# A change to a kernel

A Trainium2 kernel in Tile. Each change is traced through the code before it is run; then its result is given, and at the end why.

## The inputs

The reference program's inputs, by name, type and shape:

~~~text
x: float32 [8, 2048, 256]
adj: int32 [2048, 2048]
L0_gnn_Wq: float32 [256, 256]
L0_gnn_bq: float32 [256]
L0_gnn_Wk: float32 [256, 256]
L0_gnn_bk: float32 [256]
L0_gnn_Wv: float32 [256, 256]
L0_gnn_bv: float32 [256]
L0_gnn_Wo: float32 [256, 256]
L0_gnn_bo: float32 [256]
L0_gnn_gamma: float32 [256]
L0_gnn_beta: float32 [256]
L1_gnn_W: float32 [256, 256]
L1_gnn_a: float32 [128]
~~~

## The kernel

This version passes the check below.

~~~python
from contextlib import ExitStack
import concourse.bass as bass
import concourse.tile as tile
from concourse import mybir
from concourse.masks import make_identity
from concourse._compat import with_exitstack
F32 = mybir.dt.float32
BF16 = mybir.dt.bfloat16
I32 = mybir.dt.int32
FP8 = mybir.dt.float8e5
AF = mybir.ActivationFunctionType
ALU = mybir.AluOpType
PSUM = bass.MemoryType.PSUM
P = 128
EPS = 1e-5
GONE = -float(2**53)
NEG_MAX = -3.0e38
EDGE = 80.0
FULL = 57344.0
def bcast(ap, axis, n):
    ap = ap.unsqueeze(axis)
    shape = list(ap.shape)
    shape[axis] = n
    return ap.broadcast_to(shape)
def mean_rstd(nc, small, mv, n, tag):
    rstd = small.tile([P, n], F32, tag=tag, name=tag)
    nc.vector.tensor_scalar(rstd, mv[:, :, 1], EPS, None, ALU.add)
    nc.scalar.activation(rstd, rstd, AF.Sqrt)
    nc.vector.reciprocal(rstd, rstd)
    return rstd
def row_stats(nc, small, mv, row):
    st = small.tile([P, 6], F32, tag="st", name="st")
    nc.vector.bn_stats(st, row)
    nc.vector.bn_aggr(mv, st)
@with_exitstack
def layers(
    ctx, tc, x, adj, Wq, bq, Wk, bk, Wv, bv, Wo, bo, gamma, beta, W, a, x1, out, ident, dram, verdict
):
    nc = tc.nc
    B, N, F = x.shape
    H = 4
    DH = F // H
    QB = 512
    HALF = 2 * QB
    NQB = N // QB
    NKT = N // P
    NCH = N // 256
    NT = QB // P
    FC = F // P
    const = ctx.enter_context(tc.tile_pool(name="const_l", bufs=1))
    big = ctx.enter_context(tc.tile_pool(name="big", bufs=2))
    small = ctx.enter_context(tc.tile_pool(name="small", bufs=2))
    psum = ctx.enter_context(tc.tile_pool(name="psum", bufs=1, space=PSUM))
    ctx.enter_context(tc.manual_schedule())
    rest, used = [], [0]
    def pair(dtype=F32):
        n = QB if dtype == F32 else 2 * QB
        return psum.tile([P, 2, n], dtype, tag="big", name="big", bufs=3)
    def aux(dtype=F32):
        used[0] += 1
        return rest[0][:, 1, :] if rest else pair(dtype)[:, 0, :]
    def heads_tile(name, tag, bufs=2):
        return big.tile([P, 2, QB], F32, tag=tag, name=name, bufs=bufs)
    def load(rows, blk):
        xb = big.tile([P, NT, F], F32, tag="x", name="x", bufs=3)
        nc.sync.dma_start(xb, rows[blk * QB : (blk + 1) * QB, :].rearrange("(t p) f -> p t f", p=P))
        return xb
    def ahead(rows):
        coming = load(rows, 0)
        for blk in range(NQB):
            xb = coming
            if blk + 1 < NQB:
                coming = load(rows, blk + 1)
            yield xb
    power = const.tile([P, 1], F32, tag="power", name="power")
    nc.vector.memset(power, -0.5)
    def norms():
        rstd = small.tile([P, NKT], F32, tag="rstd", name="rstd", bufs=3)
        off = small.tile([P, NKT], F32, tag="off", name="off", bufs=3)
        return rstd, off
    def roots(mv, rstd, off, of):
        nc.gpsimd.tensor_scalar(rstd[:, of], mv[:, of, 1], EPS, None, ALU.add)
        nc.gpsimd.tensor_tensor(rstd[:, of], rstd[:, of], power.broadcast_to([P, of.stop - of.start]), ALU.pow)
        nc.gpsimd.tensor_scalar(off[:, of], mv[:, of, 0], -1.0, None, ALU.mult)
        nc.gpsimd.tensor_tensor(off[:, of], off[:, of], rstd[:, of], ALU.mult)
    def normal(xb, blk, two, norm):
        rstd, off = norm
        hs = []
        for t in (2 * two, 2 * two + 1):
            n = blk * NT + t
            h = big.tile([P, F], F32, tag="h", name="h", bufs=3)
            nc.scalar.activation(
                h, xb[:, t, :], AF.Relu, scale=rstd[:, n : n + 1], bias=off[:, n : n + 1]
            )
            hs.append(h)
        return hs
    def narrow(to, lhsT, rhs, start, stop):
        for j in range(0, P, 32):
            nc.tensor.matmul(to[j : j + 32], lhsT[:, j : j + 32], rhs, start=start, stop=stop)
    def flip(to, tile):
        nc.tensor.transpose(to, tile, ident)
    def turn(hs, two, hT):
        ps = aux().rearrange("p (t c r) -> p c t r", t=2, c=FC)
        for u in range(2):
            for c in range(FC):
                flip(ps[:, c, u, :], hs[u][:, c * P : (c + 1) * P])
        nc.scalar.copy(
            hT[:, :, two * 256 : (two + 1) * 256].rearrange("p c (t r) -> p c t r", t=2), ps
        )
    def block_turned(xb, blk, norm, hT):
        hs = normal(xb, blk, 0, norm)
        yield True
        turn(hs, 0, hT)
        hs = normal(xb, blk, 1, norm)
        yield
        turn(hs, 1, hT)
        yield
    def sides(rhs, two, hT):
        ps = aux().rearrange("p (t f) -> p t f", t=2)
        for u in range(2):
            t = 2 * two + u
            for ic in range(FC):
                narrow(
                    ps[:, u, :],
                    hT[:, ic, t * P : (t + 1) * P],
                    rhs[:, ic, :],
                    start=(ic == 0),
                    stop=(ic == FC - 1),
                )
        return ps
    aside = []
    quiet = []
    here = [-3]
    def tick():
        moved = False
        for steps_of in list(quiet):
            got = next(steps_of, quiet)
            if got is quiet:
                quiet.remove(steps_of)
            moved = moved or got is not False
        return moved
    def advance():
        moved = tick()
        for steps_of in list(aside):
            got = next(steps_of, aside)
            if got is aside:
                aside.remove(steps_of)
            moved = moved or got is not False
            if got is None:
                if here[0] < 0:
                    aside.append(aside.pop(aside.index(steps_of)))
                break
        return moved
    def drain(until=lambda: False):
        while not until() and advance():
            pass
    limit = const.tile([P, NQB, NKT, QB], FP8, tag="limit", name="limit")
    below = const.tile([P, NQB, 2 * NT], I32, tag="below", name="below")
    made = []
    identb = const.tile([P, P], BF16, tag="identb", name="identb")
    nc.vector.tensor_copy(identb, ident)
    ones = const.tile([P, 32], F32, tag="ones", name="ones")
    nc.vector.memset(ones, 1.0)
    adj_in = [big.tile([P, 1024], I32, tag="kv", name="adj_in", bufs=12) for _ in range(3)]
    masks = big.tile([P, 2, 1024], BF16, tag="kv", name="masks", bufs=12)
    def make_limit(qb):
        parts = [(t, half) for t in range(NT) for half in range(2)]
        def fetch(k):
            t, half = parts[k]
            q0 = qb * QB + t * P
            raw = adj_in[(qb * len(parts) + k) % 3]
            nc.sync.dma_start(raw, adj[q0 : q0 + P, half * 1024 : (half + 1) * 1024])
            return raw
        def cast(k):
            m = masks[:, k % 2, :]
            nc.scalar.copy(m, raws[k])
            nc.vector.tensor_reduce(
                below[:, qb, k : k + 1], raws[k], mybir.AxisListType.X, ALU.min
            )
            return m
        raws = [fetch(k) for k in range(3)]
        yield True
        m = cast(0)
        yield True
        for k, (t, half) in enumerate(parts):
            if k + 3 < len(parts):
                raws.append(fetch(k + 3))
            ps = aux(BF16).rearrange("p (k q) -> p k q", q=P)
            for j in range(8):
                nc.tensor.transpose(ps[:, j, :], m[:, j * P : (j + 1) * P], identb)
            nc.vector.tensor_scalar(
                limit[:, qb, half * 8 : (half + 1) * 8, t * P : (t + 1) * P],
                ps, 0.0, 0.5, ALU.not_equal, ALU.subtract, saturate=False,
            )
            if k + 1 < len(parts):
                m = cast(k + 1)
            else:
                made.append(qb)
            yield
    def other_limits():
        for qb in range(1, NQB):
            yield from make_limit(qb)
    qkv, norm_of = {}, {}
    TURN = (1, NCH - 2, 2 * NCH - 2, 3 * NCH + 1)
    def first_of(b):
        return (b - 1) * NQB * NCH
    def block(b, blk, xb, turned, qs, ks, vs):
        def due(*slots):
            return b == 0 or here[0] >= first_of(b) + slots[blk]
        while not due(*TURN):
            yield False
        hT = big.tile([P, FC, QB], F32, tag="hT", name="hT", bufs=1)
        yield from block_turned(xb, blk, norm_of[b], hT)
        turned.append(blk)
        while b == 1 and len(made) < NQB:
            yield False
        for name in ("qkv" if blk == 2 else "kvq"):
            while not due(*{
                "k": (0, 0, 3 * NCH - 1, 3 * NCH + 1),
                "v": (0, 0, 3 * NCH + 1, 3 * NCH + 3),
                "q": (NCH - 2, 2 * NCH - 2, 3 * NCH - 2, 4 * NCH - 2),
            }[name]):
                yield False
            if name == "v":
                r = big.tile([P, NT, F], F32, tag="kv", name="v", bufs=12)
                for two in range(NT // 2):
                    nc.scalar.copy(r[:, 2 * two : 2 * two + 2, :], sides(wT["v"], two, hT))
                    if two == 1:
                        vs.append(r)
                    yield
                continue
            if name == "q":
                r = big.tile([P, FC, QB], F32, tag="q", name="qT", bufs=4)
            else:
                r = big.tile([P, FC, QB], F32, tag="kv", name="kT", bufs=12)
            for oc in range(FC):
                ps = aux()
                for ic in range(FC):
                    narrow(
                        ps,
                        wT[name][:, ic, oc * P : (oc + 1) * P],
                        hT[:, ic, :],
                        start=(ic == 0),
                        stop=(ic == FC - 1),
                    )
                nc.scalar.activation(
                    r[:, oc, :], ps, AF.Identity, bias=bcol[name][:, oc : oc + 1], scale=PART[name]
                )
                if oc == FC - 1:
                    (qs if name == "q" else ks).append(r)
                yield
    def batch(b):
        qkv[b] = ([], [], [])
        rstd, off = norm_of[b] = norms()
        mv = small.tile([P, NKT, 2], F32, tag="mv", name="mv", bufs=1)
        ready, turned = [], []
        def slot():
            n = here[0]
            while b and here[0] < n + 1:
                yield False
        def statistics():
            for blk in range(NQB):
                while (
                    here[0] < first_of(b) + TURN[blk] - 2 or len(turned) < blk
                    if b
                    else blk > len(turned) + 1
                ):
                    yield False
                xb = load(x[b], blk)
                yield True
                yield from slot()
                for t in range(NT):
                    row_stats(nc, small, mv[:, blk * NT + t, :], xb[:, t, :])
                    if b and t % 2:
                        yield True
                roots(mv, rstd, off, slice(blk * NT, (blk + 1) * NT))
                yield from slot()
                ready.append(xb)
        quiet.append(statistics())
        for blk in range(NQB):
            while len(ready) <= blk:
                yield False
            yield from block(b, blk, ready[blk], turned, *qkv[b])
    first_batch, first_limit = batch(0), make_limit(0)
    next(first_batch)
    for _ in range(2):
        next(quiet[0])
    PART = {"q": 0.5 / EDGE, "k": 1.0}
    wT = {}
    for name, w in (("q", Wq), ("k", Wk), ("v", Wv), ("o", Wo)):
        raw = big.tile([P, FC, F], F32, tag="c", name="w_raw")
        nc.sync.dma_start(raw, w.rearrange("(c p) f -> p c f", p=P))
        if name == "k":
            next(first_limit)
        if name == "o":
            got = big.tile([P, FC, F], F32, tag="c", name="w_halves")
            for oc in range(FC):
                nc.vector.tensor_copy(
                    got[:, oc, :].rearrange("p (s h d) -> p h s d", s=2, h=H),
                    raw[:, oc, :].rearrange("p (h s d) -> p h s d", s=2, h=H),
                )
            raw = got
        wT[name] = const.tile([P, FC, F], F32, tag=f"w{name}", name=f"w{name}")
        for ic in range(FC):
            ps = aux()[:, :F]
            for oc in range(FC):
                nc.tensor.transpose(
                    ps[:, oc * P : (oc + 1) * P], raw[:, oc, ic * P : (ic + 1) * P], ident
                )
            nc.scalar.copy(wT[name][:, ic, :], ps)
    bcol = {}
    for name, v in (("q", bq), ("k", bk)):
        bcol[name] = const.tile([P, FC], F32, tag=f"b{name}", name=f"b{name}")
        nc.sync.dma_start(bcol[name], v.rearrange("(c p) -> p c", p=P))
    nc.scalar.mul(bcol["q"], bcol["q"], PART["q"])
    brow = {}
    for name, v in (("o", bo), ("gamma", gamma), ("beta", beta)):
        brow[name] = const.tile([P, F], F32, tag=f"r{name}", name=f"r{name}")
        nc.sync.dma_start(brow[name], v.partition_broadcast(P))
    bv_col = small.tile([P, 2], F32, tag="bv", name="bv", bufs=1)
    for s in range(2):
        for h in range(H):
            f0 = h * DH + 32 * s
            nc.sync.dma_start(bv_col[32 * h : 32 * h + 32, s : s + 1], bv[f0 : f0 + 32].unsqueeze(1))
    spread_bv = big.tile([P, 2, P], F32, tag="h", name="spread_bv", bufs=3)
    nc.vector.tensor_copy(spread_bv, bcast(bv_col, 2, P))
    def bias():
        ps = aux()[:, :F]
        for s in range(2):
            nc.tensor.matmul(
                ps, spread_bv[:, s, :], wT["o"][:, s, :], start=(s == 0), stop=(s == 1)
            )
        nc.vector.scalar_tensor_tensor(brow["o"], ps, float(NCH), brow["o"], ALU.mult, ALU.add)
        yield
    def scores(qb, kt, hp, qs, ks):
        ps = pair()
        for hh in range(2):
            own = slice(hh * DH, (hh + 1) * DH)
            nc.tensor.matmul(
                ps[:, hh, :],
                ks[kt // NT][own, hp, (kt % NT) * P : (kt % NT + 1) * P],
                qs[qb][own, hp, :],
                start=True,
                stop=True,
            )
        e = heads_tile("E", "E", 10)
        nc.vector.scalar_tensor_tensor(
            e, ps, -0.5, bcast(limit[:, qb, kt, :], 1, 2), ALU.max, ALU.min
        )
        return e
    def exponential(e):
        nc.scalar.activation(e, e, AF.Exp, scale=0.25 * EDGE)
    def weigh(kt, part, es, vs, both, first):
        for h in range(H):
            mine = slice(h * DH + 32 * part, h * DH + 32 * part + 32)
            nc.tensor.matmul(
                both[32 * h : 32 * h + 32, part, :],
                vs[kt // NT][:, kt % NT, mine],
                es[h // 2][:, h % 2, :],
                start=first,
                stop=not first,
            )
    def add_up(es, sums):
        for h in range(H):
            nc.tensor.matmul(
                sums[32 * h : 32 * h + 32, :], ones, es[h // 2][:, h % 2, :], start=True, stop=True
            )
    def divide(sums):
        s = big.tile([P, QB], F32, tag="s", name="s", bufs=1)
        nc.scalar.copy(s, sums)
        got = small.tile([P, 16], F32, tag="sum", name="sum")
        nc.sync.dma_start(got, s[0:P:32, :].rearrange("h (j i) -> h j i", i=16))
        return got
    def spread(got):
        nc.vector.reciprocal(got, got)
        held = dram.tile([H, QB], F32, tag="inv", name="inv", bufs=3)
        nc.sync.dma_start(held.rearrange("h (j i) -> (h j) i", i=16), got)
        r = big.tile([P, QB], F32, tag="r", name="r", bufs=1)
        for h in range(H):
            nc.sync.dma_start(r[32 * h : 32 * h + 32, :], held[h, :].partition_broadcast(32))
        return r
    def accumulate(acc, both, r, first):
        to = acc if first else heads_tile("c", "c")
        for part in range(2):
            nc.vector.tensor_tensor(to[:, part, :], both[:, part, :], r, ALU.mult)
        if not first:
            nc.gpsimd.tensor_tensor(acc, acc, to, ALU.add)
    def finish(b, qb, acc):
        rstd, off = norm_of[b]
        xb = load(x[b], qb)
        n = here[0]
        while here[0] < n + 1:
            yield False
        yield True
        o = big.tile([P, NT, F], F32, tag="o", name="o")
        for t in range(NT):
            i = qb * NT + t
            nc.scalar.activation(
                o[:, t, :], xb[:, t, :], AF.Relu, scale=rstd[:, i : i + 1], bias=off[:, i : i + 1]
            )
        nc.gpsimd.tensor_tensor(o, o, bcast(brow["o"], 1, NT), ALU.add)
        yield True
        while here[0] < n + 2:
            yield False
        mv = small.tile([P, NT, 2], F32, tag="mv2", name="mv2")
        for two in range(NT // 2):
            ps = aux().rearrange("p (t f) -> p t f", t=2)
            for u in range(2):
                t = 2 * two + u
                for part in range(2):
                    narrow(
                        ps[:, u, :],
                        acc[:, part, t * P : (t + 1) * P],
                        wT["o"][:, part, :],
                        start=(part == 0),
                        stop=(part == 1),
                    )
            mine = o[:, 2 * two : 2 * two + 2, :]
            nc.vector.tensor_tensor(mine, mine, ps, ALU.add)
        yield
        for t in range(NT):
            row_stats(nc, small, mv[:, t, :], o[:, t, :])
        rstd2 = small.tile([P, NT], F32, tag="rstd2", name="rstd2")
        off2 = small.tile([P, NT], F32, tag="off2", name="off2")
        roots(mv, rstd2, off2, slice(0, NT))
        yield True
        n = here[0]
        while here[0] < n + 1:
            yield False
        for t in range(NT):
            nc.scalar.activation(
                o[:, t, :], o[:, t, :], AF.Identity,
                scale=rstd2[:, t : t + 1], bias=off2[:, t : t + 1],
            )
            if t == 1:
                yield True
        for k in range(3):
            if k == 1:
                xb = load(x[b], qb)
            yield True
            n = here[0]
            while here[0] < n + 1:
                yield False
            more = (bcast(brow["gamma"], 1, NT), bcast(brow["beta"], 1, NT), xb)[k]
            nc.gpsimd.tensor_tensor(o, o, more, ALU.add if k else ALU.mult)
        nc.gpsimd.dma_start(
            x1[b][qb * QB : (qb + 1) * QB, :].rearrange("(t p) f -> p t f", p=P), o
        )
        yield True
        n = here[0]
        while here[0] < n + 1:
            yield False
        for t in range(NT):
            row_stats(nc, small, moments[:, b, qb * NT + t, :], o[:, t, :])
        yield True
    shared = {}
    moments = const.tile([P, B, NKT, 2], F32, tag="moments", name="moments")
    least = const.tile([P, B, H], F32, tag="least", name="least")
    spans = const.tile([P, B, 2 * H], F32, tag="spans", name="spans")
    def sources_of(W, a):
        w = const.tile([P, FC, F], F32, tag="wq", name="w")
        nc.sync.dma_start(w, W.rearrange("(c p) f -> p c f", p=P))
        a_sb = big.tile([P, 4, DH], F32, tag="h", name="a", bufs=3)[:, :2, :]
        nc.sync.dma_start(a_sb, a.rearrange("(s d) -> s d", s=2).partition_broadcast(P))
        yield True
        wa = const.tile([P, FC, 32], F32, tag="wa", name="wa")
        nc.gpsimd.memset(wa, 0.0)
        for ic in range(FC):
            for s in range(2):
                prod = big.tile([P, H, DH], F32, tag="h", name="prod", bufs=3)
                nc.gpsimd.tensor_tensor(
                    prod, w[:, ic, :].rearrange("p (h d) -> p h d", h=H), bcast(a_sb[:, s, :], 1, H), ALU.mult
                )
                yield True
                nc.vector.tensor_reduce(
                    wa[:, ic, H * s : H * s + H], prod, mybir.AxisListType.X, ALU.add
                )
        shared["w"], shared["wa"] = w, wa
    def preparation(b):
        w, wa = shared["w"], shared["wa"]
        rstd, off = norms()
        roots(moments[:, b], rstd, off, slice(0, NKT))
        norm = rstd, off
        yield True
        er = const.tile([P, NQB, P], F32, tag="wv", name="er")
        hTs = []
        for blk, xb in enumerate(ahead(x1[b])):
            if blk == 0:
                yield True
            hT = big.tile([P, FC, QB], F32, tag="kv", name="hT1", bufs=12)
            yield from block_turned(xb, blk, norm, hT)
            ps = aux()[:, :P]
            for ic in range(FC):
                for c in range(NT):
                    nc.tensor.matmul(
                        ps[32 * c : 32 * c + 32, :],
                        wa[:, ic, :],
                        hT[:, ic, c * P : (c + 1) * P],
                        start=(ic == 0),
                        stop=(ic == FC - 1),
                    )
            nc.scalar.copy(er[:, blk, :], ps)
            hTs.append(hT)
            yield
        ends = small.tile([P, 2], F32, tag="ends", name="ends")
        nc.vector.tensor_reduce(ends[:, 0:1], er, mybir.AxisListType.XY, ALU.max)
        nc.vector.tensor_reduce(ends[:, 1:2], er, mybir.AxisListType.XY, ALU.min)
        held = dram.tile([2 * H, NQB, NT, P], F32, tag=f"er{b}", name=f"er{b}")
        for c in range(NT):
            nc.sync.dma_start(held[:, :, c, :], er[32 * c : 32 * c + 2 * H, :, :])
        bounds = dram.tile([P, 2], F32, tag=f"ends{b}", name=f"ends{b}")
        nc.sync.dma_start(bounds, ends)
        gm = big.tile([P, P, 2], F32, tag="h", name="gm", bufs=3)
        nc.sync.dma_start(
            gm.rearrange("p k s -> p (k s)"), bounds.rearrange("k s -> (k s)").partition_broadcast(P)
        )
        for _ in range(3):
            yield True
        top = small.tile([P, 2 * H], F32, tag="top", name="top")
        low = small.tile([P, 2 * H], F32, tag="bottom", name="bottom")
        each = gm.rearrange("p (c k) s -> p s k c", k=32)
        nc.vector.tensor_reduce(top, each[:, 0, : 2 * H, :], mybir.AxisListType.X, ALU.max)
        nc.vector.tensor_reduce(low, each[:, 1, : 2 * H, :], mybir.AxisListType.X, ALU.min)
        off_s = small.tile([P, H], F32, tag="off_s", name="off_s")
        nc.scalar.activation(off_s, top[:, :H], AF.Copy, scale=-0.8)
        off_d = small.tile([P, H], F32, tag="off_d", name="off_d")
        nc.scalar.activation(off_d, top[:, H:], AF.Copy, scale=-1.0)
        nc.gpsimd.tensor_tensor(spans[:, b, :], top, low, ALU.subtract)
        nc.gpsimd.tensor_tensor(least[:, b, :], top[:, :H], low[:, H:], ALU.add)
        yield True
        ps = aux().rearrange("p (b k) -> p b k", k=P)
        for blk in range(NQB):
            flip(ps[:, blk, :], er[:, blk, :])
        ed = ps.rearrange("p b (c k) -> p (b c) k", k=32)[:, :, H : 2 * H]
        far = small.tile([P, NKT, H], F32, tag="far", name="far")
        nc.vector.scalar_tensor_tensor(far, ed, -0.8, bcast(off_s, 1, NKT), ALU.mult, ALU.add)
        logs = small.tile([P, NKT // 2, 2, H], F32, tag="logs", name="logs", bufs=1)
        nc.vector.tensor_tensor(
            logs.rearrange("p n s h -> p (n s) h"), ed, bcast(off_d, 1, NKT), ALU.add
        )
        yield
        quot = small.tile([P, NKT // 2, H], F32, tag="quot", name="quot")
        nc.gpsimd.tensor_tensor(quot, logs[:, :, 0, :], logs[:, :, 1, :], ALU.subtract)
        nc.scalar.activation(far, far, AF.Exp)
        share = small.tile([P, NKT // 2, 2, H], F32, tag="share", name="share")
        nc.scalar.activation(share, logs, AF.Exp)
        yield True
        nc.scalar.activation(quot, quot, AF.Exp)
        for_sums = big.tile([P, NKT // 2, H, 32], F32, tag="o", name="for_sums")
        nc.scalar.copy(for_sums, bcast(share[:, :, 1, :], 3, 32))
        yield True
        while b == 0 and here[0] < (B - 1) * NQB * NCH + 3 * NCH + 4:
            yield False
        qn = []
        flat = share.rearrange("p n s h -> p (n s) h")
        for blk in range(NQB):
            q = big.tile([P, NT, F], F32, tag="kv", name="qn", bufs=12)
            for two in range(2):
                ps = sides(w, two, hTs[blk])
                n = blk * NT + 2 * two
                nc.vector.tensor_tensor(
                    q[:, 2 * two : 2 * two + 2, :].rearrange("p t (h d) -> p (t h) d", h=H),
                    ps.rearrange("p t (h d) -> p (t h) d", h=H),
                    bcast(flat[:, n : n + 2, :].rearrange("p t h -> p (t h)"), 2, DH),
                    ALU.mult,
                )
                if two == 1:
                    qn.append(q)
                if blk == NQB - 1 and two == 1:
                    shared[b] = qn, held, off_s, far, quot, for_sums
                yield
    def fill(qb):
        while here[0] < (B - 1) * NQB * NCH + qb * NCH + NCH - 1:
            yield False
        for two in range(NKT // 2):
            mine = limit[:, qb, 2 * two : 2 * two + 2, :]
            nc.scalar.activation(mine, mine, AF.Relu, scale=2.0 * FULL, saturate=False)
            yield True
    def last_batch():
        yield from batch(B - 1)
        yield from sources_of(W, a)
        yield from preparation(0)
    steps = [(b, qb, c) for b in range(B) for qb in range(NQB) for c in range(NCH)]
    aside += [first_batch, first_limit]
    for _ in range(6):
        advance()
    aside.append(bias())
    accs = {}
    def prepared(step):
        b, qb, c = step
        drain(lambda: qb in made and b in qkv and len(qkv[b][1]) > c // 2 and len(qkv[b][0]) > qb)
        qs, ks, _ = qkv[b]
        tiles = [[scores(qb, 2 * c + k, hp, qs, ks) for hp in range(2)] for k in range(2)]
        for e in tiles[0]:
            exponential(e)
        yield tiles
        for e in tiles[1]:
            exponential(e)
        added = []
        for hp in range(2):
            both = heads_tile("add", "add")
            nc.gpsimd.tensor_tensor(both, tiles[0][hp], tiles[1][hp], ALU.add)
            added.append(both)
        yield added
    weights = {}
    for n in range(-2, len(steps)):
        here[0] = n
        if n >= 0:
            b, qb, c = steps[n]
            if n == 0:
                aside.append(other_limits())
            b1 = 1 if n == 1 else b + 2 if (qb, c) == (NQB - 1, NCH - 2) else B
            if b1 < B:
                aside.append(batch(b1) if b1 + 1 < B else last_batch())
            if b == B - 1 and c == NCH - 2:
                aside.append(fill(qb))
            drain(lambda: len(qkv[b][2]) > c // 2)
            both = psum.tile([P, 2, QB], F32, tag="both", name="both")
            def contexts(k):
                for part in range(2):
                    weigh(2 * c + k, part, weights[n][0][k], qkv[b][2], both, k == 0)
            contexts(0)
        used[0] = 0
        advance()
        coming = prepared(steps[n + 2]) if n + 2 < len(steps) else iter(())
        weights[n + 2] = [next(coming, None)]
        inside = -1 <= n < len(steps) - 1
        if inside:
            sums = pair()[:, 0, :]
            add_up(weights[n + 1][1], sums)
            got = divide(sums)
        weights[n + 2].append(next(coming, None))
        if n >= 0:
            contexts(1)
            if c == 0:
                accs[qb] = heads_tile("acc", "acc")
            accumulate(accs[qb], both, r, c == 0)
            weights.pop(n)
            if c == NCH - 1:
                quiet.append(finish(b, qb, accs[qb]))
        if inside:
            r = spread(got)
        if n < NQB * NCH or used[0] == 0 or qb == NQB - 1 or qb == 0 and c < NCH // 2:
            advance()
        else:
            tick()
    inverse_most = const.tile([P, 4 * B], F32, tag="most", name="most")
    def sources(held, hp, half):
        es = []
        for hh in range(2):
            e = big.tile([P, HALF], F32, tag="add", name="es")
            nc.sync.dma_start(
                e,
                held[2 * hp + hh, 2 * half : 2 * half + 2, :, :]
                .rearrange("b c p -> (b c p)")
                .partition_broadcast(P),
            )
            es.append(e)
        return es
    def nears(es, hp, off_s):
        got = []
        for hh in range(2):
            h = 2 * hp + hh
            near = places[hh]
            nc.scalar.activation(
                near.rearrange("p b q -> p (b q)"), es[hh], AF.Exp, scale=0.8, bias=off_s[:, h : h + 1]
            )
            got.append(near)
        return got
    def clipped(jt, hp, half, near, far):
        got = []
        for hh in range(2):
            h = 2 * hp + hh
            e = heads_tile("e", "E", 10)
            nc.vector.scalar_tensor_tensor(
                e, near[hh], far[:, jt, h : h + 1], limit[:, 2 * half : 2 * half + 2, jt, :],
                ALU.max, ALU.min,
            )
            got.append(e)
        return got
    def weigh_rows(jt, hp, es, qn, acc):
        for blk in range(2):
            for q in range(4):
                nc.tensor.matmul(
                    acc[32 * q : 32 * q + 32, blk, :],
                    qn[jt // NT][:, jt % NT, hp * P + 32 * q : hp * P + 32 * q + 32],
                    es[q // 2][:, blk, :],
                    start=(jt == 0),
                    stop=(jt == NKT - 1),
                )
    def add_up_rows(m, hp, parts, for_sums, den):
        for k, ts in enumerate(parts):
            for q in range(4):
                nc.tensor.matmul(
                    den[32 * q : 32 * q + 32, :],
                    for_sums[:, m, 2 * hp + q // 2, :],
                    ts[q // 2][:, q % 2, :],
                    start=(m == 0 and k == 0),
                    stop=(m == NKT // 2 - 1 and k + 1 == len(parts)),
                )
    def mine(to, blk, hp):
        return to[blk * QB : (blk + 1) * QB, hp * P : (hp + 1) * P].rearrange("(t p) f -> p t f", p=P)
    def ending(k, cT, dT):
        b, hp, half = passes[k]
        xs = big.tile([P, 2, NT, P], F32, tag="acc", name="xh")
        for blk in range(2):
            nc.sync.dma_start(xs[:, blk, :, :], mine(x1[b], 2 * half + blk, hp))
        yield True
        ps = aux().rearrange("p (c k) -> p c k", c=NT)
        for c in range(NT):
            flip(ps[:, c, :], dT[:, c * P : (c + 1) * P])
        r = small.tile([P, 2, NT, 2], F32, tag="inverse", name="inverse")
        nc.vector.reciprocal(r, ps.rearrange("p c (h b k) -> p b c h k", h=2, b=2)[:, :, :, :, 0])
        nc.vector.tensor_reduce(
            inverse_most[:, k : k + 1], r.rearrange("p b c h -> p (b c h)"), mybir.AxisListType.X, ALU.max
        )
        yield
        for blk in range(2):
            ps = aux().rearrange("p (t f) -> p t f", t=NT)
            for t in range(NT):
                flip(ps[:, t, :], cT[:, blk, t * P : (t + 1) * P])
            both = big.tile([P, 2, NT, P], F32, tag="c", name="z")
            z, low = both[:, 0, :, :], both[:, 1, :, :]
            nc.vector.tensor_tensor(
                z.rearrange("p t (h d) -> p (t h) d", h=2),
                ps.rearrange("p t (h d) -> p (t h) d", h=2),
                bcast(r[:, blk, :, :].rearrange("p c h -> p (c h)"), 2, DH),
                ALU.mult,
            )
            yield
            xh = xs[:, blk, :, :]
            nc.scalar.activation(low, z, AF.Relu, scale=-1.0)
            nc.scalar.activation(low, low, AF.Exp, scale=-1.0)
            nc.scalar.activation(z, z, AF.Relu)
            nc.scalar.activation(xh, xh, AF.Copy, bias=-1.0)
            yield True
            nc.gpsimd.tensor_tensor(z, z, low, ALU.add)
            nc.gpsimd.tensor_tensor(xh, xh, z, ALU.add)
            yield True
            nc.sync.dma_start(mine(out[b], 2 * half + blk, hp), xh)
    LAG = 2
    places = [pair() for _ in range(3)]
    rest.append(places[2])
    passes = [(b, hp, half) for b in range(B) for hp in range(2) for half in range(2)]
    rounds = [(k, jt) for k in range(len(passes)) for jt in range(NKT)]
    drain(lambda: 0 in shared)
    following, near = {0: sources(shared[0][1], 0, 0)}, []
    def begun(k, jt):
        b, hp, half = passes[k]
        if jt == 0:
            near[:] = nears(following.pop(k), hp, shared[b][2])
        return clipped(jt, hp, half, near, shared[b][3])
    ready = [begun(*rounds[0]), begun(*rounds[1])]
    due, ts, acc, den = [], None, None, None
    for s, (k, jt) in enumerate(rounds):
        here[0] = len(steps) + s // 4
        b, hp, half = passes[k]
        qn, held, off_s, far, quot, for_sums = shared[b]
        if s + 2 < len(rounds):
            ready.append(begun(*rounds[s + 2]))
        now = ready.pop(0)
        if jt == 0:
            acc = psum.tile([P, 2, QB], F32, tag="both", name="acc1")
            if hp == half == 0 and b + 1 < B:
                aside.append(preparation(b + 1))
        if jt == (2 if k % 4 < 3 else 8) and k + 1 < len(passes):
            b1, hp1, half1 = passes[k + 1]
            drain(lambda: b1 in shared)
            following[k + 1] = sources(shared[b1][1], hp1, half1)
        weigh_rows(jt, hp, now, qn, acc)
        if jt % 2 == 0:
            ts = []
            for hh in range(2):
                t = heads_tile("t", "q", 4)
                h = 2 * hp + hh
                nc.scalar.activation(t, now[hh], AF.Copy, scale=quot[:, jt // 2, h : h + 1])
                ts.append(t)
        elif jt + 1 < NKT:
            for hh in range(2):
                nc.gpsimd.tensor_tensor(ts[hh], ts[hh], now[hh], ALU.add)
            due.append((s + LAG, jt // 2, [ts]))
        else:
            cT = big.tile([P, 2, QB], F32, tag="hT", name="cT", bufs=1)
            for blk in range(2):
                nc.scalar.copy(cT[:, blk, :], acc[:, blk, :])
            due.append((s, jt // 2, [ts, now]))
        while due and due[0][0] <= s:
            _, m, parts = due.pop(0)
            if m == 0:
                den = rest[0][:, 0, :]
            add_up_rows(m, hp, parts, for_sums, den)
        if jt == NKT - 1:
            dT = const.tile([P, QB], F32, tag="wk", name="dT")
            nc.scalar.copy(dT, den)
            aside.insert(0, ending(k, cT, dT))
        if jt != NKT - 3:
            advance()
    drain()
    bad = small.tile([P, 4], F32, tag="bad", name="bad", bufs=1)
    worst = small.tile([P, 4], F32, tag="worst", name="worst", bufs=1)
    nc.vector.tensor_reduce(worst[:, 0:1], spans, mybir.AxisListType.XY, ALU.max)
    nc.vector.tensor_reduce(worst[:, 1:2], least, mybir.AxisListType.XY, ALU.min)
    nc.vector.tensor_reduce(worst[:, 2:3], inverse_most, mybir.AxisListType.X, ALU.max)
    lowest = small.tile([P, 1], I32, tag="lowest", name="lowest", bufs=1)
    nc.vector.tensor_reduce(lowest, below, mybir.AxisListType.XY, ALU.min)
    nc.vector.tensor_copy(worst[:, 3:4], lowest)
    for k, (bound, op) in enumerate(
        ((60.0, ALU.is_gt), (-12.0, ALU.is_lt), (1e26, ALU.is_gt), (0.0, ALU.is_lt))
    ):
        nc.vector.tensor_scalar(bad[:, k : k + 1], worst[:, k : k + 1], bound, None, op)
    ps = aux()
    nc.tensor.matmul(ps[:1, :4], ones[:, 0:1], bad, start=True, stop=True)
    total = small.tile([1, 1], F32, tag="total", name="total", bufs=1)
    nc.vector.tensor_reduce(total, ps[:1, :4], mybir.AxisListType.X, ALU.add)
    nc.vector.tensor_scalar(verdict, total, 0.0, None, ALU.is_gt)
@with_exitstack
def gat_layer(ctx, tc, x1, adj, W, a, out, ident):
    nc = tc.nc
    B, N, F = out.shape
    H = 4
    D = F // H
    BLK = 512
    NB = N // BLK
    NT = BLK // P
    NI = N // P
    FC = F // P
    const = ctx.enter_context(tc.tile_pool(name="a_const", bufs=1))
    rows = ctx.enter_context(tc.tile_pool(name="a_rows", bufs=5))
    wide = ctx.enter_context(tc.tile_pool(name="a_wide", bufs=3))
    work = ctx.enter_context(tc.tile_pool(name="a_work", bufs=2))
    small = ctx.enter_context(tc.tile_pool(name="a_small", bufs=4))
    ps_big = ctx.enter_context(tc.tile_pool(name="a_ps_big", bufs=2, space=PSUM))
    ps_pj = ctx.enter_context(tc.tile_pool(name="a_ps_pj", bufs=1, space=PSUM))
    ps_o = ctx.enter_context(tc.tile_pool(name="a_ps_o", bufs=2, space=PSUM))
    def load_x(b, blk):
        xb = rows.tile([P, NT, F], F32, tag="x", name="x")
        nc.sync.dma_start(
            xb, x1[b][blk * BLK : (blk + 1) * BLK, :].rearrange("(t p) f -> p t f", p=P)
        )
        return xb
    first = [load_x(0, blk) for blk in range(NB)]
    w_sb = const.tile([P, FC, F], F32, tag="w", name="w")
    nc.sync.dma_start(w_sb, W.rearrange("(c p) f -> p c f", p=P))
    a_src = const.tile([P, 2], F32, tag="a_src", name="a_src")
    nc.vector.memset(a_src, 0.0)
    a_col = const.tile([P, 1], F32, tag="a_col", name="a_col")
    for hh in range(2):
        own = slice(hh * D, (hh + 1) * D)
        nc.sync.dma_start(a_src[own, hh : hh + 1], a[:D].unsqueeze(1))
        nc.sync.dma_start(a_col[own, :], a[D:].unsqueeze(1))
    a_dst = const.tile([P, P], F32, tag="a_dst", name="a_dst")
    nc.vector.tensor_copy(a_dst, a_col.broadcast_to([P, P]))
    mask = []
    for i in range(NI):
        raw = wide.tile([P, N], I32, tag="wide", name="adj_in")
        nc.sync.dma_start(raw, adj[i * P : (i + 1) * P, :])
        m = const.tile([P, N], BF16, tag=f"mask{i}", name=f"mask{i}")
        nc.vector.tensor_scalar(m, raw, 0.0, GONE, ALU.is_le, ALU.mult)
        mask.append(m)
    def pj():
        return ps_pj.tile([P, 1024], F32, tag="pj", name="pj")
    def project(xb):
        mv = small.tile([P, NT, 2], F32, tag="mv", name="mv", bufs=2)
        for t in range(NT):
            row_stats(nc, small, mv[:, t, :], xb[:, t, :])
        rstd = mean_rstd(nc, small, mv, NT, "rstd")
        ps = pj().rearrange("p (c f) -> p c f", c=2)
        for t in range(NT):
            h = work.tile([P, F], F32, tag="h", name="h")
            nc.vector.tensor_scalar(h, xb[:, t, :], mv[:, t, 0:1], 0.0, ALU.subtract, ALU.max)
            nc.scalar.activation(h, h, AF.Copy, scale=rstd[:, t : t + 1])
            for c in range(FC):
                nc.tensor.transpose(
                    ps[:, c, t * P : (t + 1) * P], h[:, c * P : (c + 1) * P], ident
                )
        hT = work.tile([P, FC, BLK], F32, tag="hT", name="hT", bufs=1)
        nc.scalar.copy(hT, ps)
        ps = pj().rearrange("p (t f) -> p t f", t=NT)
        for t in range(NT):
            for ic in range(FC):
                nc.tensor.matmul(
                    ps[:, t, :],
                    hT[:, ic, t * P : (t + 1) * P],
                    w_sb[:, ic, :],
                    start=(ic == 0),
                    stop=(ic == FC - 1),
                )
        qn = rows.tile([P, NT, F], F32, tag="qn", name="qn", bufs=7)
        nc.vector.tensor_copy(qn, ps)
        ps = pj().rearrange("p (c f) -> p c f", c=2)
        for oc in range(FC):
            for ic in range(FC):
                nc.tensor.matmul(
                    ps[:, oc, :],
                    w_sb[:, ic, oc * P : (oc + 1) * P],
                    hT[:, ic, :],
                    start=(ic == 0),
                    stop=(ic == FC - 1),
                )
        qT = rows.tile([P, FC, BLK], F32, tag="qT", name="qT", bufs=4)
        nc.scalar.copy(qT, ps)
        ps = pj()[:, : NT * H].rearrange("p (t h) -> p t h", h=H)
        for t in range(NT):
            for oc in range(FC):
                nc.tensor.matmul(
                    ps[:, t, 2 * oc : 2 * oc + 2],
                    qT[:, oc, t * P : (t + 1) * P],
                    a_src,
                    start=True,
                    stop=True,
                )
        es = small.tile([P, NT, H], F32, tag="es", name="es", bufs=8)
        nc.vector.tensor_scalar(es, ps, 0.8, None, ALU.mult)
        return xb, qn, qT, es
    def destinations(h, blocks):
        own = slice((h % 2) * D, (h % 2 + 1) * D)
        ed = work.tile([P, N], F32, tag="ed", name="ed")
        ed02 = work.tile([P, N], F32, tag="ed02", name="ed02")
        for two in range(NB // 2):
            ps = pj()
            for k in range(2):
                nc.tensor.matmul(
                    ps[:, k * BLK : (k + 1) * BLK],
                    a_dst[own, :],
                    blocks[2 * two + k][2][own, h // 2, :],
                    start=True,
                    stop=True,
                )
            cols = slice(two * 1024, (two + 1) * 1024)
            nc.vector.tensor_copy(ed[:, cols], ps)
            nc.scalar.activation(ed02[:, cols], ps, AF.Copy, scale=0.2)
        return ed, ed02
    def attend(h, i, ed, ed02, blocks):
        es = blocks[i // NT][3]
        e = wide.tile([P, N], F32, tag="wide", name="e")
        nc.vector.scalar_tensor_tensor(
            e, ed, es[:, i % NT, h : h + 1], ed02, ALU.add, ALU.max
        )
        top = small.tile([P, 1], F32, tag="top", name="top")
        nc.vector.tensor_tensor_reduce(
            e, e, mask[i], 1.0, NEG_MAX, ALU.add, ALU.max, top
        )
        nc.vector.tensor_scalar(top, top, -1.0, None, ALU.mult)
        return e, top
    def exponentials(e, top):
        den = small.tile([P, 1], F32, tag="den", name="den")
        nc.scalar.activation(e, e, AF.Exp, bias=top, accum_out=den)
        return den
    def turn(e):
        eT = []
        for half in range(2):
            ps = ps_big.tile([P, 8, P], F32, tag="eT", name="eT_ps")
            for k in range(8):
                j = half * 8 + k
                nc.tensor.transpose(ps[:, k, :], e[:, j * P : (j + 1) * P], ident)
            t = wide.tile([P, 8, P], F32, tag="eT", name="eT")
            nc.scalar.copy(t, ps)
            eT.append(t)
        return eT
    def weigh(h, eT, blocks):
        ps = ps_o.tile([P, D], F32, tag="o", name="o_ps")
        for j in range(NI):
            nc.tensor.matmul(
                ps,
                eT[j // 8][:, j % 8, :],
                blocks[j // NT][1][:, j % NT, h * D : (h + 1) * D],
                start=(j == 0),
                stop=(j == NI - 1),
            )
        return ps
    def finish(b, h, i, ps, den, blocks):
        r = small.tile([P, 1], F32, tag="r", name="r")
        nc.vector.reciprocal(r, den)
        lo = small.tile([P, D], F32, tag="lo", name="lo", bufs=2)
        hi = small.tile([P, D], F32, tag="hi", name="hi", bufs=2)
        nc.vector.tensor_scalar(lo, ps, r, 0.0, ALU.mult, ALU.min)
        nc.vector.tensor_scalar(hi, ps, r, 0.0, ALU.mult, ALU.max)
        nc.scalar.activation(lo, lo, AF.Exp)
        nc.gpsimd.tensor_scalar(lo, lo, -1.0, None, ALU.add)
        nc.gpsimd.tensor_tensor(hi, hi, lo, ALU.add)
        xb = blocks[i // NT][0]
        mine = xb[:, i % NT, h * D : (h + 1) * D]
        nc.gpsimd.tensor_tensor(mine, mine, hi, ALU.add)
        if h == H - 1 and i % NT == NT - 1:
            blk = i // NT
            nc.gpsimd.dma_start(
                out[b, blk * BLK : (blk + 1) * BLK, :].rearrange("(t p) f -> p t f", p=P), xb
            )
    blocks = [project(xb) for xb in first]
    steps = [(h, i) for h in range(H) for i in range(NI)]
    last = len(steps) - 1
    for b in range(B):
        eds = {0: destinations(0, blocks)}
        e, top = attend(*steps[0], *eds[0], blocks)
        den = exponentials(e, top)
        weighed = None
        following = []
        for n, (h, i) in enumerate(steps):
            if n < last:
                h1, i1 = steps[n + 1]
                e1, top1 = attend(h1, i1, *eds[h1], blocks)
            eT = turn(e)
            if n < last:
                den1 = exponentials(e1, top1)
            if n:
                finish(b, *steps[n - 1], *weighed, blocks)
            weighed = weigh(h, eT, blocks), den
            if i == NI // 2 and h + 1 < H:
                eds[h + 1] = destinations(h + 1, blocks)
            if h == H - 1 and i in (5, 9, 13) and b + 1 < B:
                following.append(project(load_x(b + 1, len(following))))
            e, den = e1, den1
        finish(b, *steps[last], *weighed, blocks)
        if b + 1 < B:
            following.append(project(load_x(b + 1, len(following))))
        blocks = following
@with_exitstack
def adj_preln_kernel(
    ctx: ExitStack,
    tc: tile.TileContext,
    x, adj, Wq, bq, Wk, bk, Wv, bv, Wo, bo, gamma, beta, W, a, out,
):
    nc = tc.nc
    B, N, F = x.shape
    const = ctx.enter_context(tc.tile_pool(name="const", bufs=1))
    dram = ctx.enter_context(tc.tile_pool(name="dram", bufs=1, space=bass.MemoryType.DRAM))
    ident = const.tile([P, P], F32, tag="ident", name="ident")
    make_identity(nc, ident)
    x1 = [dram.tile([N, F], F32, tag=f"x1_{b}", name=f"x1_{b}") for b in range(B)]
    verdict = const.tile([1, 1], I32, tag="verdict", name="verdict")
    layers(
        tc, x, adj, Wq, bq, Wk, bk, Wv, bv, Wo, bo, gamma, beta, W, a, x1, out, ident, dram, verdict
    )
    with tc.If(nc.values_load(verdict, min_val=0, max_val=1) != 0):
        gat_layer(tc, x1, adj, W, a, out, ident)
_INS = [
    "x", "adj", "L0_gnn_Wq", "L0_gnn_bq", "L0_gnn_Wk", "L0_gnn_bk", "L0_gnn_Wv", "L0_gnn_bv",
    "L0_gnn_Wo", "L0_gnn_bo", "L0_gnn_gamma", "L0_gnn_beta", "L1_gnn_W", "L1_gnn_a",
]
_OUTS = [((8, 2048, 256), "float32")]
def kernel(**inputs):
    import numpy as _np
    import concourse.bacc as _bacc
    import concourse.tile as _tile
    from concourse import mybir as _mybir
    from concourse.bass_utils import run_bass_kernel_spmd as _run
    nc = _bacc.Bacc("TRN2", target_bir_lowering=False, num_devices=1)
    arrays, args = {}, []
    for name in _INS:
        v = _np.ascontiguousarray(inputs[name])
        arrays[f"in_{name}_dram"] = v
        args.append(
            nc.dram_tensor(
                f"in_{name}_dram", v.shape, _mybir.dt.from_np(v.dtype), kind="ExternalInput"
            ).ap()
        )
    for i, (shape, dtype) in enumerate(_OUTS):
        dt = _mybir.dt.from_np(_np.dtype(dtype))
        args.append(nc.dram_tensor(f"out_{i}_dram", shape, dt, kind="ExternalOutput").ap())
    with _tile.TileContext(nc) as tc:
        adj_preln_kernel(tc, *args)
    r = _run(nc, [arrays], core_ids=[0])
    got = tuple(r.results[0][f"out_{i}_dram"] for i in range(len(_OUTS)))
    return got[0]
~~~

## The check

Each version is built for the chip and then run in the instruction-level simulator with its race detector on. The run must end, and the outputs must be finite and agree with the reference within bounds. A version can fail by a data race, a semaphore race, a deadlock, NaN or inf, wrong values, a read of memory that it has not written, or a refusal by the build. The simulator fills memory that was never written with NaN and refuses most reads of bytes that still belong to an earlier tile. Tile gives a tile its slot at its first write; tiles of one tag take their slots in the order in which the code first writes them, while other ready work may be reordered; a deadlock over slots is found when the kernel is built. The race detector takes semaphore waits and drains, with what follows from them, as order. Queue order serves between TensorE's matmuls and transposes, except in the row-tile case below; on another engine it does not order a compute instruction's write after an earlier compute instruction's read, whatever the distance. It also counts as data races, when nothing orders them, two engines on one PSUM bank and 32-partition quadrant, reads included; two matmuls from different row tiles of one tiling mode into one bank and quadrant; and two Pool instructions in which different Q7 cores both read or both write the same 16 partitions, the cores being counted from each operand's start partition. A wait on an engine's compute instruction covers its earlier compute instructions. Most reads of SBUF or PSUM bytes last written under another tensor's name are refused, padding included.

## Change 1, to the kernel above

~~~diff
--- before.py
+++ after.py
@@ -56,6 +56,8 @@
     def pair(dtype=F32):
         n = QB if dtype == F32 else 2 * QB
         return psum.tile([P, 2, n], dtype, tag="big", name="big", bufs=3)
+    def banks(name):
+        return [psum.tile([P, QB], F32, tag=f"both{k}", name=name) for k in range(2)]
     def aux(dtype=F32):
         used[0] += 1
         return rest[0][:, 1, :] if rest else pair(dtype)[:, 0, :]
@@ -131,6 +133,10 @@
     aside = []
     quiet = []
     here = [-3]
+    def later():
+        n = here[0]
+        while here[0] < n + 1:
+            yield False
     def tick():
         moved = False
         for steps_of in list(quiet):
@@ -139,8 +145,8 @@
                 quiet.remove(steps_of)
             moved = moved or got is not False
         return moved
-    def advance():
-        moved = tick()
+    def advance(all_of=True):
+        moved = all_of and tick()
         for steps_of in list(aside):
             got = next(steps_of, aside)
             if got is aside:
@@ -271,8 +277,6 @@
                 yield from slot()
                 for t in range(NT):
                     row_stats(nc, small, mv[:, blk * NT + t, :], xb[:, t, :])
-                    if b and t % 2:
-                        yield True
                 roots(mv, rstd, off, slice(blk * NT, (blk + 1) * NT))
                 yield from slot()
                 ready.append(xb)
@@ -354,7 +358,7 @@
         for h in range(H):
             mine = slice(h * DH + 32 * part, h * DH + 32 * part + 32)
             nc.tensor.matmul(
-                both[32 * h : 32 * h + 32, part, :],
+                both[part][32 * h : 32 * h + 32, :],
                 vs[kt // NT][:, kt % NT, mine],
                 es[h // 2][:, h % 2, :],
                 start=first,
@@ -382,7 +386,7 @@
     def accumulate(acc, both, r, first):
         to = acc if first else heads_tile("c", "c")
         for part in range(2):
-            nc.vector.tensor_tensor(to[:, part, :], both[:, part, :], r, ALU.mult)
+            nc.vector.tensor_tensor(to[:, part, :], both[part], r, ALU.mult)
         if not first:
             nc.gpsimd.tensor_tensor(acc, acc, to, ALU.add)
     def finish(b, qb, acc):
@@ -400,7 +404,7 @@
             )
         nc.gpsimd.tensor_tensor(o, o, bcast(brow["o"], 1, NT), ALU.add)
         yield True
-        while here[0] < n + 2:
+        while here[0] < n + 3:
             yield False
         mv = small.tile([P, NT, 2], F32, tag="mv2", name="mv2")
         for two in range(NT // 2):
@@ -423,33 +427,22 @@
         rstd2 = small.tile([P, NT], F32, tag="rstd2", name="rstd2")
         off2 = small.tile([P, NT], F32, tag="off2", name="off2")
         roots(mv, rstd2, off2, slice(0, NT))
-        yield True
-        n = here[0]
-        while here[0] < n + 1:
-            yield False
+        yield from later()
         for t in range(NT):
             nc.scalar.activation(
                 o[:, t, :], o[:, t, :], AF.Identity,
                 scale=rstd2[:, t : t + 1], bias=off2[:, t : t + 1],
             )
-            if t == 1:
-                yield True
         for k in range(3):
             if k == 1:
                 xb = load(x[b], qb)
-            yield True
-            n = here[0]
-            while here[0] < n + 1:
-                yield False
+            yield from later()
             more = (bcast(brow["gamma"], 1, NT), bcast(brow["beta"], 1, NT), xb)[k]
             nc.gpsimd.tensor_tensor(o, o, more, ALU.add if k else ALU.mult)
         nc.gpsimd.dma_start(
             x1[b][qb * QB : (qb + 1) * QB, :].rearrange("(t p) f -> p t f", p=P), o
         )
-        yield True
-        n = here[0]
-        while here[0] < n + 1:
-            yield False
+        yield from later()
         for t in range(NT):
             row_stats(nc, small, moments[:, b, qb * NT + t, :], o[:, t, :])
         yield True
@@ -615,13 +608,13 @@
             if b == B - 1 and c == NCH - 2:
                 aside.append(fill(qb))
             drain(lambda: len(qkv[b][2]) > c // 2)
-            both = psum.tile([P, 2, QB], F32, tag="both", name="both")
+            both = banks("both")
             def contexts(k):
                 for part in range(2):
                     weigh(2 * c + k, part, weights[n][0][k], qkv[b][2], both, k == 0)
             contexts(0)
         used[0] = 0
-        advance()
+        advance(n < 0)
         coming = prepared(steps[n + 2]) if n + 2 < len(steps) else iter(())
         weights[n + 2] = [next(coming, None)]
         inside = -1 <= n < len(steps) - 1
@@ -682,7 +675,7 @@
         for blk in range(2):
             for q in range(4):
                 nc.tensor.matmul(
-                    acc[32 * q : 32 * q + 32, blk, :],
+                    acc[blk][32 * q : 32 * q + 32, :],
                     qn[jt // NT][:, jt % NT, hp * P + 32 * q : hp * P + 32 * q + 32],
                     es[q // 2][:, blk, :],
                     start=(jt == 0),
@@ -760,7 +753,7 @@
             ready.append(begun(*rounds[s + 2]))
         now = ready.pop(0)
         if jt == 0:
-            acc = psum.tile([P, 2, QB], F32, tag="both", name="acc1")
+            acc = banks("acc1")
             if hp == half == 0 and b + 1 < B:
                 aside.append(preparation(b + 1))
         if jt == (2 if k % 4 < 3 else 8) and k + 1 < len(passes):
@@ -782,7 +775,7 @@
         else:
             cT = big.tile([P, 2, QB], F32, tag="hT", name="cT", bufs=1)
             for blk in range(2):
-                nc.scalar.copy(cT[:, blk, :], acc[:, blk, :])
+                nc.scalar.copy(cT[:, blk, :], acc[blk])
             due.append((s, jt // 2, [ts, now]))
         while due and due[0][0] <= s:
             _, m, parts = due.pop(0)
~~~

### Trace

1. The diff, hunk by hunk.
- `banks(name)`: two PSUM tiles `[P, QB]` F32, tags `both0` and `both1`, one 2 KiB bank each.
- `later()`: a generator that waits for the next `here[0]`.
- `advance(all_of=True)`: the tick of `quiet` becomes optional.
- `statistics`: the yields between row pairs go.
- `weigh` and `accumulate`: `both[part]` replaces the middle index.
- `finish`: the projection waits for `n + 3`; three waits become `later()`; several `yield True` go.
- Main loop: `banks("both")`, and `advance(n < 0)` in place of the first `advance()`.
- Rounds: `acc = banks("acc1")`, `acc[blk]` in `weigh_rows` and in the `cT` copy.

2. PSUM space. Tag `big` has 3 tiles of 2 banks, so 6. Tags `both0` and `both1` in a pool with `bufs=1` add 2, giving 8, as before. `acc1` uses the same tags and shape, so no bank is added. `verdict`'s `aux()` uses `rest[0]`.

3. Does the split disturb accumulation? Part 0 writes `both[0][32h:32h+32, :]` with start for `k == 0` and stop for `k == 1`; part 1 does so in its own bank. The Trainium skill (PSUM) states that `first_mm` clears one bank in the quadrants written. Each h has its own quadrant and each part its own bank. No group clears another; this matches the old layout, where index `part` was already one bank. In `weigh_rows`, `acc[blk]` has start at jt 0 and stop at jt 15. Closed.

4. Could a reader meet a writer in a bank? `accumulate` multiplies `both[part]` on VectorE after `contexts(1)`. The next step's `banks` reuses each slot, and its first matmul needs the release of the old tile, that is after the VectorE read. Both reads precede the next `contexts(0)` in code, so no cycle arises. `both` is rebound only at the next n, and `contexts` is redefined then too.

5. Pacing of `statistics`. The suspicion: with one tick per step, are `ks` late, so that `drain` stops without its condition and `ks[...]` fails? Let L be the load's step. New: L load, L+1 `slot` sets n, L+2 rows and `roots`, L+3 (end tick) `ready.append`. Old: a load in the first tick gave ready at the first tick of L+3; a load in the second tick gave L+4. The new one is at most half a step later and sometimes earlier.

6. Batch b ≥ 2, f = `first_of(b)`. Block 0: from b = 4 on, load f-1, ready f+2, in an `advance` since qb 0, c 2; batch 1 runs late, so b = 2 loads at f+2 and b = 3 at f. Block 3: load f+23, ready f+26 (for b = 2, f+24 and f+27), and f+24 to f+31 have `qb == NQB - 1`, so `advance`. `ks` length 4 is needed by `prepared` at n = f+36. Q of block 3 is due f+30 and needed at f+54. Ample.

7. Batch 1, the tight one: its blocks wait for `len(made) < NQB`. Latest, `drain` forces the fourth limit at n = 22. Then k, v, q of block 0 take 22 to 25, block 1 turns at 26, `turned` has 2 at 27, load of block 2 at 27, ready 30, turned at 32. Load of block 3 at 32, slot 33, rows 34, ready 35 with `normal` in the same advance. At n = 36 the drain can do the turn and the two k halves. Step 38 (c = 6) then finds `len(ks) > 3`. The old order was ready only at 36, so the change does not worsen this case.

8. Batch 0: `mv` has `bufs=1`. Is statistics(0) over before statistics(1) writes? `slot` does not wait for b = 0. The first `advance` of n = 0 gives `turned` 2, and a tick of its drain for `len(ks) > 1` loads block 3; the end advance of n = 0 does its rows. Batch 1 is appended at n = 1. Closed.

9. `finish`, n0 the step of c = 7: n0 load; n0+1 yield; n0+2 writes `o`; n0+3 projection; n0+4 stats; n0+5 scale; n0+6 gamma and load; n0+7 beta; n0+8 `xb` add and DMA; n0+9 the last read of `o`. The next finish writes its `o` at n0+10, or at a second tick of n0+9, after the older one, which stands first in `quiet`. So only one `o` of `finish` is live.

10. This matters because `for_sums` also takes tag `o` (2 slots) and lives through its passes. With `for_sums(0)` plus one finish, 2 are live. Accounted for.

11. After the loop: finish(7,3) has n0 = 255 and `here[0] = 256 + s // 4`. s=0 yield, s=1 writes `o`, s=8 projection, s=9 stats, s=12 scale, s=16 gamma, s=20 beta, s=24 add and DMA, s=28 last `row_stats`. Meanwhile preparation(1), appended at s=0, would write `for_sums(1)`, a third `o`. Is that earlier than s=28?

12. Count its calls: 1 roots, 2 loads, 4 per block (3 to 18), 19 to 21 the three yields, 22 `top`, 23 `ps`, 24 `quot`, 25 `for_sums`. Rounds 0 to 12 give calls 1 to 13; s=13 has no advance (`jt != NKT - 3`); s=14 gives 14. `ending` stands first from s=15: its yields are True, None, None, True, True, None, True, True, end. None breaks, so s=16, 17 and 20 give no call. Then 15 at s=15, 16 at 18, 17 at 19, 18 at 21, 19 at 22, 20 at 23, 21 at 24, 22 at 25, 23 at 26, 24 at 27, 25 at 28. The same advance at s=28 ticks `quiet` first, so `row_stats` on `o` precedes `for_sums`. No cycle, though with no round to spare.

13. Tag `x`, 3 slots. preparation(0) holds 2; `finish` holds one at a time (n0 to n0+2, n0+6 to n0+8), and at n0+8 the older uses its tile before the newer loads. Total 3. In the rounds, the first finish `x` is used in the tick of s=1, before call 2 loads two; the load at s=16 meets only one held.

14. Tag `acc`, 2 slots: acc(qb) is read at n0+3, while acc(qb+2) is first written at n0+9. In the rounds it is read at s=8, before `xh` at s=15. `rstd`/`off` have 3: finish(b,3) reads at n0+2 = 32(b+1)+1, when b, b+1 and b+2 are the live ones. `rstd2`, `off2`, `mv2` live one or two steps.

15. Are `moments` and `x1` of batch 7 complete before their readers? preparation(7) is appended at the start of batch 6's passes, hundreds of rounds after s=28. preparation(0) reads batch 0, complete long before.

16. The weighing: arithmetic is unchanged, and banks and quadrants match the earlier layout. The riskiest new access is `for_sums(1)` taking the slot of the last finish's `o` at s=28; `moved = all_of and tick()`, run before `aside`, closes it. No fault was found, so the forecast is a pass, with the remaining risk in slot counts with no margin.

Verdict before the run: it passes the check (chance of passing: 85 in 100).

### Result

The version passed the check. It also gave the right result on a Trainium2 chip.

## Why change 1 passed

A near version deadlocked:

~~~text
DeadlockException: Deadlock detected!
Tile for_sums_23311 (needed by I-23312, InstTensorCopy from kernel.py::548) is waiting for a slot of tag 'o' of pool 'big' (bufs=2); all of that tag's slots are held by o_22598, o_23304.
Tile big_23432 (needed by I-23433, InstMatmult from kernel.py::339) is waiting for a slot of tag 'big' (without tag= or offset=, a tile's tag is its name) of pool 'psum' (bufs=3); all of that tag's slots are held by big_23348, big_23384, big_23402.
If the tiles on a line above must be live at the same time, raise bufs= for their tag or give some of them another tag.
  line 1058, in kernel: with _tile.TileContext(nc) as tc:
~~~

From that version to this one:

~~~diff
--- before.py
+++ after.py
@@ -134,4 +134,8 @@
     quiet = []
     here = [-3]
+    def later():
+        n = here[0]
+        while here[0] < n + 1:
+            yield False
     def tick():
         moved = False
@@ -424,8 +428,5 @@
         off2 = small.tile([P, NT], F32, tag="off2", name="off2")
         roots(mv, rstd2, off2, slice(0, NT))
-        yield True
-        n = here[0]
-        while here[0] < n + 1:
-            yield False
+        yield from later()
         for t in range(NT):
             nc.scalar.activation(
@@ -436,8 +437,5 @@
             if k == 1:
                 xb = load(x[b], qb)
-            yield True
-            n = here[0]
-            while here[0] < n + 1:
-                yield False
+            yield from later()
             more = (bcast(brow["gamma"], 1, NT), bcast(brow["beta"], 1, NT), xb)[k]
             nc.gpsimd.tensor_tensor(o, o, more, ALU.add if k else ALU.mult)
@@ -445,8 +443,5 @@
             x1[b][qb * QB : (qb + 1) * QB, :].rearrange("(t p) f -> p t f", p=P), o
         )
-        yield True
-        n = here[0]
-        while here[0] < n + 1:
-            yield False
+        yield from later()
         for t in range(NT):
             row_stats(nc, small, moments[:, b, qb * NT + t, :], o[:, t, :])
~~~

The tightest place is tag `o` of pool `big`, two slots shared by `finish`'s `o` and by `for_sums`. The order on each engine is fixed by the code, so a tile whose slot is freed only by an instruction that stands later on the same engine, or that depends on one that does, never starts (rule from code and message).

With `advance(n < 0)`, a main step normally gives `quiet` one tick. `later()` takes `n = here[0]` in the tick that did the work, so each wait costs one step. After the load at n0, `o` is written at n0+2 and last read by `row_stats` at n0+9; the next finish writes its own at n0+10. One `o` lives, and `for_sums` can hold the other slot.

The near version yields `True` first and reads `here[0]` one tick later. Each of its five waits costs two steps: `row_stats` falls at n0+14, so two `o` tiles overlap from n0+10. The message shows this: for_sums_23311 waits while o_22598 and o_23304 hold both slots. It is likely batch 0's `for_sums`, since batch 1's would find that one holding a slot. The `psum` line is likely a consequence.

In the rounds both forms end at s=28, because `here[0]` moves every four rounds; there the tick before `aside` puts `row_stats` ahead of `for_sums(1)`.

The trace in hindsight. Steps 9 and 10 decided it: `o` spans n0+2 to n0+9, the next begins at n0+10, and `for_sums` takes the second slot. Recounting gives the same numbers, and step 12's 25 calls of `preparation(1)` also end at s=28. Step 16 names s=28 as the riskiest place; the near version shows the overlap inside the main loop, which step 9 closes, to be the sharper one. The pass settles the slot counts of steps 9 to 14 for the build, and step 7's estimated pacing of batch 1 as far as the run needed it. The separate chip run gave the right result. No step rested on a left-out line.

To carry over. When a change alters how often a cooperative generator is ticked or where it samples its step counter, recount each tile's first write to last read in steps, and add every other user of that tag against `bufs`.
